# A change to a kernel

A Trainium2 kernel in raw Bass. Each change is traced through the code before it is run; then its result is given, and at the end why.

## The inputs

From the reference program:

~~~python
kernel_name = 'mk_gnn_ffn_d2_gnn_r8_5fb8da'
~~~

The reference program's inputs, by name, type and shape:

~~~text
x: float32 [6250, 256]
src: int32 [100000]
dst: int32 [100000]
L0_gnn_weight: float32 [256, 256]
L0_gnn_attn_l: float32 [4, 64]
L0_gnn_attn_r: float32 [4, 64]
L0_ffn_router_w1: float32 [256, 128]
L0_ffn_router_b1: float32 [128]
L0_ffn_router_w2: float32 [128, 6]
L0_ffn_router_b2: float32 [6]
L0_ffn_expert_w1: float32 [6, 256, 256]
L0_ffn_expert_b1: float32 [6, 256]
L0_ffn_expert_w2: float32 [6, 256, 256]
L0_ffn_expert_b2: float32 [6, 256]
L0_ffn_expert_w3: float32 [6, 256, 256]
L0_ffn_expert_b3: float32 [6, 256]
L1_gnn_W: float32 [256, 256]
L1_gnn_att_src: float32 [4, 64]
L1_gnn_att_dst: float32 [4, 64]
L1_gnn_bias: float32 [256]
L1_ffn_Wg: float32 [256, 8]
L1_ffn_bg: float32 [8]
L1_ffn_W1: float32 [8, 256, 1024]
L1_ffn_b1: float32 [8, 1024]
L1_ffn_W2: float32 [8, 1024, 256]
L1_ffn_b2: float32 [8, 256]
~~~

## The kernel

This version passes the check below. Parts that the changes do not touch are left out, as marked.

~~~python
import concourse.bass as bass
from concourse import mybir
from contextlib import ExitStack
F32 = mybir.dt.float32
I32 = mybir.dt.int32
F32R = mybir.dt.float32r
BF16 = mybir.dt.bfloat16
ALU = mybir.AluOpType
ACT = mybir.ActivationFunctionType
AX = mybir.AxisListType
P = 128
NODES, DIM = 6250, 256
EDGES = 100000
HEADS, CH = 4, 64
TILES = -(-NODES // P)
# ... lines 16 to 19 left out
KC = DIM // P
EPS = 1e-5
MT = 256
# ... lines 23 to 29 left out
NT = (2 * NODES) // MT + E1 + 2
BLANK = max(E0, E1) * CAP
DUMP = BLANK + MT
YDUMP = 2 * NODEROWS
CHUNKS = (6, 6, 5)
OFFS = (0, 6 * P, 12 * P)
SE = sum(CHUNKS) * P
GRAN = 32
NGRAN = EDGES // GRAN
# ... lines 39 to 41 left out
SEG = SE // GRAN
MAXSTEPS = -(-NGRAN // SEG)
# ... lines 44 to 46 left out
def lift(eng, sems):
    for s in sems:
        eng.sem_inc(s, 1)
def freed(eng, sem, n):
    eng.wait_ge(sem, n + 1)
class Chain:
    def __init__(self, eng, sem, base=0):
        self.eng, self.sem, self.base, self.n = eng, sem, base, 0
    def mark(self, ins):
        self.n += 1
        ins.then_inc(self.sem, 1)
    def settle(self):
        self.eng.wait_ge(self.sem, self.base + self.n)
    def link(self, ins):
        self.mark(ins)
        self.settle()
def gnn_moe(nc, out, x, src, dst, L0_gnn_weight, L0_gnn_attn_l, L0_gnn_attn_r, L0_ffn_router_w1, L0_ffn_router_b1, L0_ffn_router_w2, L0_ffn_router_b2, L0_ffn_expert_w1, L0_ffn_expert_b1, L0_ffn_expert_w2, L0_ffn_expert_b2, L0_ffn_expert_w3, L0_ffn_expert_b3, L1_gnn_W, L1_gnn_att_src, L1_gnn_att_dst, L1_gnn_bias, L1_ffn_Wg, L1_ffn_bg, L1_ffn_W1, L1_ffn_b1, L1_ffn_W2, L1_ffn_b2):
    with ExitStack() as whole:
        K = Shared()
        K.nc = nc
        def tools(stack, tag):
            def sb(name, shape, dt=F32):
                return stack.enter_context(nc.sbuf_tensor(f"{tag}_{name}", shape, dt))
            def pb(name, shape, dt=F32):
                return stack.enter_context(nc.psum_tensor(f"{tag}_{name}", shape, dt))
# ... lines 72 to 75 left out
            def sem(name, software=False):
                if software:
                    return whole.enter_context(nc.semaphore(f"{tag}_{name}"))
                if len(used) == len(bank):
                    bank.append(whole.enter_context(nc.semaphore(f"phase{(K.phase - 1) % 2}_{len(bank)}")))
                used.append(bank[len(used)])
                return used[-1]
            return sb, pb, sem
        def clear_last(eng):
            for s in K.last_used:
                eng.sem_clear(s)
        K.banks, K.phase, K.used = ([], []), 0, []
        K.clear_last = clear_last
        K.tools = tools
        sb, pb, sem = tools(whole, "g")
        def dram(name, shape, dt=F32):
            return nc.dram_tensor(name, shape, dt, kind="Internal").ap()
        K.T0 = dram("xt_ar", [TILES * P, DIM + 4])
        K.AL = dram("al", [TILES * P, 4])
        K.T1 = dram("h_as", [TILES * P, DIM + 4])
        K.XS = dram("slot_rows", [DUMP + 2 * P, WIDE])
        K.YS = dram("expert_out", [YDUMP + (max(E0, E1) + 1) * MT, DIM])
        K.SRCP = dram("src_padded", [EDGES + SE], I32)
        K.DSTP = dram("dst_padded", [EDGES + SE])
        K.GR = dram("granule_range", [2, NGRAN])
        K.RT = dram("tile_range", [TILES, 2])
        K.X = sb("x", [P, TILES, DIM])
        K.ident = sb("ident", [P, P])
        K.iota = sb("iota", [P, 512])
        K.pid = sb("pid", [P, 1])
        K.valid = sb("valid", [P, 1])
        K.valids = sb("valids", [P, TILES, 1])
        K.dump = sb("dump", [P, TILES, 2])
        K.vneg = sb("vneg", [P, 1])
        K.eps = sb("eps", [P, 1])
        K.tri = sb("tri", [P, P], BF16)
        K.ones = sb("ones", [P, P], BF16)
        K.onesf = sb("onesf", [P, max(TILES, NT)])
        K.POS = sb("slot_of", [P, TILES, 2], I32)
        K.WT = sb("weight_of", [P, TILES, 2])
        K.TE = sb("slot_tiles", [P, NT, 6], I32)
# ... lines 117 to 122 stand in the diff
        setup(K, src, dst)
        project(K, "a0", "load", x=x, gat_weights=(L0_gnn_weight, L0_gnn_attn_r, L0_gnn_attn_l))
        project(K, "a1", "attn0", router=(L0_ffn_router_w1, L0_ffn_router_b1, L0_ffn_router_w2, L0_ffn_router_b2))
        experts(K, "e0", E0, L0_ffn_expert_w1, L0_ffn_expert_b1, H0, ACT.Relu,
                L0_ffn_expert_w2, L0_ffn_expert_b2, L0_ffn_expert_w3, L0_ffn_expert_b3)
# ... lines 128 to 132 left out
def setup(K, src, dst):
    nc = K.nc
    with ExitStack() as stack:
        sb, pb, sem = K.tools(stack, "s")
# ... lines 137 to 144 left out
        loaded = sem("loaded")
        dst_in = sem("dst_in")
        ready = sem("ready")
        stored = sem("stored")
        with nc.Block() as block:
            @block.gpsimd
            def _(gp):
                for n, (t, pat) in enumerate(((K.iota, [[1, 512]]), (K.pid, [[1, 1]]))):
                    nc.gpsimd.iota(t[:, :], pattern=pat, base=0, channel_multiplier=n,
                                   allow_small_or_imprecise_dtypes=True).then_inc(made, 1)
                nc.gpsimd.memset(K.ident[:, :], 0.0).then_inc(made, 1)
                nc.gpsimd.memset(K.ones[:, :], 1.0).then_inc(made, 1)
                gp.wait_ge(made, 4)
                nc.gpsimd.affine_select(out=K.ident[:, :], in_=K.ident[:, :], compare_op=ALU.not_equal, fill=1.0,
                                        base=0, pattern=[[-1, P]], channel_multiplier=1).then_inc(made, 1)
                nc.gpsimd.affine_select(out=K.tri[:, :], in_=K.ones[:, :], compare_op=ALU.is_gt, fill=0.0,
                                        base=0, pattern=[[1, P]], channel_multiplier=-1).then_inc(made, 1)
            @block.vector
            def _(v):
# ... lines 164 to 189 left out
            def _(sp):
                sp.dma_start(dload[:, :], dst.rearrange("(p e) -> p e", p=EROWS)).then_inc(dst_in, 16)
                full = (TILES - 1) * P
                sp.wait_ge(ready, 6)
                for t, s in ((K.dstI, dst), (K.srcI, src)):
                    sp.dma_start(t[:, 0:TILES - 1], s[0:full].rearrange("(t p) -> p t", p=P),
                                 allow_slow_non_contiguous=True).then_inc(loaded, 16)
                    sp.dma_start(t[0:TAIL, TILES - 1:TILES], s[full:NODES].rearrange("(p o) -> p o", o=1)).then_inc(loaded, 16)
                sp.wait_ge(loaded, 16 * 4)
                K.clear_last(sp)
            @block.scalar
            def _(act):
# ... lines 202 to 204 left out
                act.dma_start(K.SRCP[EDGES:EDGES + SE].rearrange("(p e) -> p e", p=P), padi[:, :]).then_inc(stored, 16)
                act.dma_start(K.DSTP[EDGES:EDGES + SE].rearrange("(p e) -> p e", p=P), padf[:, :]).then_inc(stored, 16)
# ... lines 207 to 210 left out
                act.dma_start(K.DSTP[0:EDGES].rearrange("(p e) -> p e", p=EROWS), dflt[:, :]).then_inc(stored, 16)
# ... lines 212 to 215 left out
class EdgeRanges:
    def __init__(self, K, sb, sem):
        self.K = K
        self.lo = sb("lo", [TILES, NGRAN])
        self.hi = sb("hi", [TILES, NGRAN])
        self.idx = sb("idx", [TILES, NGRAN])
        self.first = sb("first", [TILES, 1])
        self.last = sb("last", [TILES, 1])
# ... lines 224 to 230 stand in the diff
        self.step = sem("step")
        self.span_out = sem("span_out", software=True)
        self.row_in = sem("row_in", software=True)
    def load(self, gp):
        K = self.K
        gp.dma_start(self.lo[:, :], K.GR[0:1, :].rearrange("o g -> (o g)").partition_broadcast(TILES)).then_inc(self.ranges_in, 16)
        gp.dma_start(self.hi[:, :], K.GR[1:2, :].rearrange("o g -> (o g)").partition_broadcast(TILES)).then_inc(self.ranges_in, 16)
        K.nc.gpsimd.iota(self.idx[:, :], pattern=[[1, NGRAN]], base=0, channel_multiplier=0,
                         allow_small_or_imprecise_dtypes=True).then_inc(self.index_made, 1)
    def turn(self, gp):
        K = self.K
# ... lines 242 to 248 stand in the diff
        lo, hi, idx, first, last, span, cnt, cmp = self.lo, self.hi, self.idx, self.first, self.last, self.span, self.cnt, self.cmp
        ch = Chain(v, self.step)
        v.wait_ge(self.ranges_in, 32)
        v.wait_ge(self.index_made, 1)
        ch.link(nc.vector.tensor_scalar(first[:, :], K.pid[0:TILES, :], float(P), None, ALU.mult))
        ch.link(nc.vector.tensor_scalar(last[:, :], first[:, :], float(P - 1), None, ALU.add))
        ch.link(nc.vector.tensor_scalar(hi[:, :], hi[:, :], first[:, 0:1], None, ALU.is_ge))
        ch.link(nc.vector.scalar_tensor_tensor(hi[:, :], lo[:, :], last[:, 0:1], hi[:, :], ALU.is_le, ALU.mult))
# ... lines 257 to 266 left out
        assert ch.n == 13
    def table(self, v):
        nc, K = self.K.nc, self.K
        row, inc = self.row, self.inc
        ch = Chain(v, self.step, 13)
        v.wait_ge(self.row_in, 16)
        ch.link(nc.vector.tensor_tensor_scan(inc[0:1, :], K.onesf[0:1, 0:TILES], row[0:1, :, 1], 0.0, ALU.mult, ALU.add))
# ... lines 274 to 279 stand in the diff
        sb, pb, sem = K.tools(stack, tag)
        routed = not gat_weights
        if pre == "load":
            edges = EdgeRanges(K, sb, sem)
            x_in = sem("x_in", software=True)
        NC = DIM + 8 if gat_weights else (E0 if router else E1)
# ... lines 286 to 296 left out
        else:
            bias = sb("bias", [P, NC])
            E = NC
# ... lines 300 to 310 left out
            before = sb("before", [P, E], BF16)
# ... lines 312 to 320 left out
        if pre == "attn0":
            rows = sb("rows", [P, BODY, DIM + 4])
# ... lines 323 to 327 left out
        if pre == "combine":
            rows = sb("rows", [P, 2, BODY, DIM])
# ... lines 330 to 333 left out
        gathered = [sem(f"gathered{j}", software=True) for j in range(BODY)] if pre == "attn0" else None
# ... lines 335 to 338 left out
        chain = sem("chain")
# ... lines 340 to 352 left out
        passed = sem("passed")
# ... lines 354 to 367 left out
        lifts = (rows_used, o_ready, pT_ready, y_kept, pO_ready, yT_ready, rh_ready, og_free)
# ... lines 369 to 751 left out
                def transpose(i, j):
                    pe.wait_ge(y_ready, i * BODY + j + 1)
                    freed(pe, yT_ready, i * BODY + max(0, j - 1))
                    for k in range(KC):
                        last = nc.tensor.transpose(pT[j % 2][:, k * P:(k + 1) * P], yg[:, j, k * P:(k + 1) * P], K.ident[:, :])
                    last.then_inc(pT_ready, 1)
# ... lines 758 to 811 left out
def experts(K, tag, E, wa, ba, H, func, wm, bm, wl, bl):
    nc = K.nc
    HC = H // P
    units = HC + (H // P if wm is not None else 0)
    with ExitStack() as stack:
        sb, pb, sem = K.tools(stack, tag)
# ... lines 818 to 827 left out
        BA = sb("BA", [P, E * HC])
        BM = sb("BM", [P, E * HC]) if wm is not None else None
# ... lines 830 to 862 left out
        passed = sem("passed")
        ob_free = [sem(f"ob_free{b}") for b in range(2)]
        lifts = (xT_ready, to_ready, pH_ready, h_ready, wa_split, wm_split, wl_split, o_ready, *pX_ready, *tile_done, *ob_free) + ((l_ready,) if parted else ())
# ... lines 866 to 871 left out
        with nc.Block() as block:
# ... lines 873 to 945 left out
                def transpose(i, b):
                    pe.wait_ge(x_in[b], i * 16 + 16)
                    if not isinstance(i, int):
                        freed(pe, xT_ready, i * 2 + b - 1)
                    for s in range(SUB):
                        for k in range(KC):
                            last = nc.tensor.transpose(pX[b][:, k, s * P:(s + 1) * P], xs[b][:, s, k * P:(k + 1) * P], K.ident[:, :])
                    last.then_inc(pX_ready[b], 1)
# ... lines 954 to 1010 left out
            def _(act):
                act.wait_ge(biases_in, 16 * n_b)
                with act.Fori(0, act.snap(last_pair(act) + 1)) as i:
                    for b in range(2):
                        e = field(act, i * 2 + b, 0, E - 1)
                        freed(act, tile_done[b], i)
                        for u in range(units):
                            freed(act, pH_ready, (i * 2 + b) * units + u + 1)
                            dst, bias, c = (hT, BA, u) if u < HC else (mT, BM, u - HC)
                            at = bias[:, bass.ds(e * HC + c, 1)]
# ... lines 1021 to 1025 left out
            def _(v):
# ... lines 1027 to 1036 left out
                def split_others(i, b, u, before):
# ... lines 1038 to 1043 left out
                    at = slice(u * size, (u + 1) * size)
# ... lines 1045 to 1051 left out
                def low(i, b, following):
                    i2, b2 = (i, 1) if b == 0 else (i + 1, 0)
                    if following:
                        before = field(v, i2 * 2 + b2, 3, NT)
# ... lines 1056 to 1090 left out
                last = last_pair(v)
# ... lines 1092 to 1105 left out
                        o_out(i, b)
                        keep_to(i + 1, b)
                low_any(last, 1)
                o_out(last, 0)
                o_out(last, 1)
# ... lines 1111 to 1136 stand in the diff
                ch.link(V.scalar_tensor_tensor(adm[:, :, 4:8], adm[:, :, 4:8], 0.2, adm[:, :, 4:8], ALU.mult, ALU.max))
                ch.link(V.tensor_tensor(exs[:, :, :], AS, ADs, ALU.add))
                ch.link(V.scalar_tensor_tensor(exs[:, :, :], exs[:, :, :], 0.2, exs[:, :, :], ALU.mult, ALU.max))
                ch.link(V.tensor_tensor(exs[:, :, :], exs[:, :, :], adm[:, :, 4:8], ALU.subtract))
                V.tensor_scalar(exs[:, :, :], exs[:, :, :], 0.0, None, ALU.min).then_inc(self_z, 1)
            @block.gpsimd
            def _(gp):
                gp.wait_ge(gm_ready, 1)
                nc.gpsimd.partition_all_reduce(gt[:, :], gm[:, :], P, bass.bass_isa.ReduceOp.max).then_inc(gm_all, 1)
# ... lines 1146 to 1353 stand in the diff
        sb, pb, sem = K.tools(stack, "f")
        rows = [sb(f"rows{k}", [P, BODY, DIM]) for k in range(4)]
        rows_in = [sem(f"rows_in{b}") for b in range(2)]
        half = sem("half")
        done = sem("done")
        stored = sem("stored")
        with nc.Block() as block:
            @block.scalar
            def _(act):
                for i in range(TRIPS):
                    b = i % 2
                    if i >= 2:
                        act.wait_ge(done, (i - 1) * BODY)
                    for k in range(2):
                        a = k * NODEROWS + i * BODY * P
                        act.dma_start(rows[2 * b + k][:, :, :],
                                      K.YS[a:a + BODY * P, :].rearrange("(t p) d -> p t d", p=P)).then_inc(rows_in[b], 16)
            @block.vector
            def _(v):
                for i in range(TRIPS):
                    b = i % 2
                    v.wait_ge(rows_in[b], 32 * (i // 2 + 1))
                    for k in range(2):
                        if k:
                            v.wait_ge(half, (i + 1) * BODY)
                        for j in range(BODY):
                            t = i * BODY + j
                            nc.vector.scalar_tensor_tensor(K.X[:, t, :], rows[2 * b + k][:, j, :], K.WT[:, t, k:k + 1], K.X[:, t, :],
                                                           ALU.mult, ALU.add).then_inc(done if k else half, 1)
            @block.sync
            def _(sp):
                for i in range(TRIPS):
                    a, b = i * BODY, min((i + 1) * BODY, TILES - 1)
                    sp.wait_ge(done, (i + 1) * BODY)
                    sp.dma_start(out[a * P:b * P, :].rearrange("(t p) d -> p t d", p=P), K.X[:, a:b, :]).then_inc(stored, 16)
                sp.dma_start(out[(TILES - 1) * P:NODES, :], K.X[0:TAIL, TILES - 1, :]).then_inc(stored, 16)
                sp.wait_ge(stored, 16 * (TRIPS + 1))
                K.clear_last(sp)
# ... lines 1392 to 1410 left out
~~~

## The check

Each version is built for the chip and then run in the instruction-level simulator with its race detector on. The run must end, and the outputs must be finite and agree with the reference within bounds. A version can fail by a data race, a semaphore race, a deadlock, NaN or inf, wrong values, a read of memory that it has not written, or a refusal by the build. The simulator fills memory that was never written with NaN and refuses most reads of bytes that still belong to an earlier tile.

## Change 1, to the kernel above

~~~diff
--- before.py
+++ after.py
@@ -117,6 +117,8 @@
         K.PADS = sb("pads", [P, E1], I32)
         K.LAST = sb("last_pair", [P, 1], I32)
         K.ET = sb("edge_steps", [1, TILES, 3], I32)
+        K.FAST = sb("one_step_each", [P, 1])
+        K.GEN = sb("general_tiles", [1, 1], I32)
         K.AD = sb("as_ad", [P, TILES, 8])
         K.dstI = sb("dst_first", [P, TILES], I32)
         K.srcI = sb("src_first", [P, TILES], I32)
@@ -224,7 +226,8 @@
         self.span = sb("span", [TILES, 2])
         self.cnt = sb("cnt", [TILES, 1])
         self.cmp = sb("cmp", [TILES, MAXSTEPS])
-        self.row = sb("row", [1, TILES, 2])
+        self.row = sb("row", [P, TILES, 2])
+        self.most = sb("most", [P, 1])
         self.inc = sb("inc", [1, TILES])
         self.ranges_in = sem("ranges_in", software=True)
         self.index_made = sem("index_made")
@@ -242,7 +245,7 @@
         gp.wait_ge(self.step, 13)
         gp.dma_start(K.RT[:, :], self.span[:, :]).then_inc(self.span_out, 16)
         gp.wait_ge(self.span_out, 16)
-        gp.dma_start(self.row[0:1, :, :], K.RT.rearrange("(o t) k -> o t k", o=1)).then_inc(self.row_in, 16)
+        gp.dma_start(self.row[:, :, :], K.RT.rearrange("t k -> (t k)").partition_broadcast(P)).then_inc(self.row_in, 16)
         gp.wait_ge(self.row_in, 16)
     def spans(self, v):
         nc, K = self.K.nc, self.K
@@ -274,6 +277,9 @@
         ch.mark(nc.vector.tensor_scalar(K.ET[0:1, :, 0], row[0:1, :, 0], float(GRAN), None, ALU.mult))
         ch.mark(nc.vector.tensor_copy(K.ET[0:1, :, 1], row[0:1, :, 1]))
         ch.mark(nc.vector.tensor_tensor(K.ET[0:1, :, 2], inc[0:1, :], row[0:1, :, 1], ALU.subtract))
+        ch.link(nc.vector.tensor_reduce(self.most[:, :], row[:, :, 1], AX.X, ALU.max))
+        ch.link(nc.vector.tensor_scalar(K.FAST[:, :], self.most[:, :], 1.5, None, ALU.is_lt))
+        ch.mark(nc.vector.tensor_scalar(K.GEN[:, :], K.FAST[0:1, :], -float(TILES), float(TILES), ALU.mult, ALU.add))
 def project(K, tag, pre, x=None, gat_weights=None, router=None, gate=None):
     nc = K.nc
     with ExitStack() as stack:
@@ -1111,26 +1117,42 @@
 def attention(K, bias_in):
     nc = K.nc
     J = range(len(CHUNKS))
+    NJ = len(CHUNKS)
+    CH_ALL = sum(CHUNKS)
+    FIRST = [sum(CHUNKS[:j]) for j in J]
+    HALVES = [(j, a, z) for j in J for a, z in ((0, 3), (3, CHUNKS[j]))]
     with ExitStack() as stack:
         sb, pb, sem = K.tools(stack, "at")
         gm = sb("gm", [P, HEADS])
         gt = sb("gt", [P, HEADS])
         adm = sb("adm", [P, TILES, 8])
         exs = sb("exs", [P, TILES, HEADS])
+        pIds = pb("pIds", [P, 512])
+        TI = pIds[:, 0:P]
+        exp_self = pIds[:, P:P + TILES * HEADS].rearrange("p (t h) -> p t h", h=HEADS)
+        bias = sb("bias", [P, DIM])
+        GB = sb("general_bias", [P, DIM])
         pm = sem("pm")
         gm_ready = sem("gm_ready")
         gm_all = sem("gm_all")
         self_z = sem("self_z")
+        bias_ld = sem("bias_ld")
         with nc.Block() as block:
+            @block.sync
+            def _(sp):
+                sp.dma_start(GB[:, :], bias_in.partition_broadcast(P)).then_inc(bias_ld, 16)
             @block.vector
             def _(v):
                 V = nc.vector
                 ch = Chain(v, pm)
                 AS, ADs = K.AD[:, :, 0:4], K.AD[:, :, 4:8]
+                ch.mark(V.tensor_scalar(TI, K.iota[:, 0:P], 0.0, None, ALU.add))
                 ch.mark(V.tensor_reduce(gm[:, :].rearrange("p (h o) -> p h o", o=1),
                                         K.AD[:, 0:TILES - 1, 0:4].rearrange("p t h -> p h t"), AX.X, ALU.max))
                 ch.link(V.tensor_scalar(gt[:, :], K.AD[:, TILES - 1, 0:4], K.vneg[:, 0:1], None, ALU.add))
                 V.tensor_tensor(gm[:, :], gm[:, :], gt[:, :], ALU.max).then_inc(gm_ready, 1)
+                v.wait_ge(bias_ld, 16)
+                ch.mark(V.tensor_scalar(bias[:, :], GB[:, :], K.FAST[:, 0:1], None, ALU.mult))
                 v.wait_ge(gm_all, 1)
                 ch.link(V.tensor_copy(adm[:, :, 0:4], ADs))
                 ch.link(V.tensor_tensor(adm[:, :, 4:8], ADs, gt[:, :].rearrange("p (o h) -> p o h", o=1).to_broadcast([P, TILES, HEADS]), ALU.add))
@@ -1146,208 +1168,350 @@
             @block.scalar
             def _(act):
                 act.wait_ge(self_z, 1)
-                nc.scalar.activation(exs[:, :, :], exs[:, :, :], ACT.Exp)
-        idx = [sb(f"idx{j}", [P, CHUNKS[j]], I32) for j in J]
-        dcol = [sb(f"dcol{j}", [P, CHUNKS[j]]) for j in J]
-        drow = [sb(f"drow{j}", [P, CHUNKS[j] * P]) for j in J]
+                nc.scalar.activation(exp_self, exs[:, :, :], ACT.Exp)
+        idx = [sb(f"idx{b}", [P, CH_ALL], I32) for b in range(2)]
+        dcol = [sb(f"dcol{b}", [P, CH_ALL]) for b in range(2)]
+        local = [sb(f"local{b}", [P, CH_ALL]) for b in range(2)]
+        own = [sb(f"own{b}", [P, DIM + 4]) for b in range(2)]
         G = [sb(f"G{j}", [P, CHUNKS[j], DIM + 4]) for j in J]
-        OH = [sb(f"OH{j}", [P, CHUNKS[j], P]) for j in J]
+        OH = [[sb(f"OH{b}_{j}", [P, CHUNKS[j], P]) for j in J] for b in range(2)]
         OT = [sb(f"OT{j}", [P, CHUNKS[j], P]) for j in J]
         Z = [sb(f"Z{j}", [P, CHUNKS[j], HEADS]) for j in J]
-        own = sb("own", [P, DIM + 4])
-        cur = sb("cur", [P, 8])
-        TI = sb("TI", [P, P])
-        TP = sb("TP", [P, 1])
         ACC = sb("ACC", [P, DIM + 4])
-        bias = sb("bias", [P, DIM])
         res = sb("res", [P, DIM])
         rec = sb("rec", [P, HEADS])
-        pAd = [pb(f"pAd{j}", [P, 512]) for j in J]
-        pAgg = pb("pAgg", [P, 512])
-        bias_ld = sem("bias_ld")
-        init = sem("init")
-        src_in = [sem(f"src_in{j}") for j in J]
-        dst_in = [sem(f"dst_in{j}") for j in J]
+        pAd = [pb(f"pAd{b}", [P, 512]) for b in range(2)]
+        pAgg = [pb(f"pAgg{b}", [P, 512]) for b in range(2)]
+        pExs = pb("pExs", [P, 512])
+        pEx = [pExs[:, FIRST[j] * HEADS:(FIRST[j] + CHUNKS[j]) * HEADS] for j in J]
+        pTr = [pb(f"pTr{h}", [P, 512]) for h in range(2)]
+        idx_in = [sem(f"idx_in{b}") for b in range(2)]
+        dst_in = [sem(f"dst_in{b}") for b in range(2)]
+        own_in = [sem(f"own_in{b}") for b in range(2)]
+        own_used = sem("own_used")
         gathered = [sem(f"gathered{j}", software=True) for j in J]
-        onehots = [sem(f"onehots{j}") for j in J]
-        agg_done = [sem(f"agg_done{j}") for j in J]
-        own_in = sem("own_in")
-        own_used = sem("own_used")
-        cur_ready = sem("cur_ready")
+        localized = sem("localized")
+        onehots = sem("onehots")
+        turned = sem("turned")
+        ot_ready = sem("ot_ready")
         ad_ready = sem("ad_ready")
-        scored = [sem(f"scored{j}") for j in J]
+        scored = sem("scored")
         ex_ready = sem("ex_ready")
         msg_ready = sem("msg_ready")
-        acc_done = sem("acc_done")
+        agg_done = sem("agg_done")
+        acc_read = sem("acc_read")
         chain = sem("chain")
-        passed = sem("passed")
-        NJ = len(CHUNKS)
-        lifts = (own_used, acc_done, *scored, *onehots, *agg_done)
-        START, STEP, END = 3, 3 * NJ, 5
-        def tile_steps(eng, t):
-            at = slice(t, t + 1) if isinstance(t, int) else bass.ds(t, 1)
-            n = eng.value_load(K.ET[0:1, at, 1:2].rearrange("o a b -> o (a b)"), min_val=1, max_val=MAXSTEPS)
-            s0 = eng.value_load(K.ET[0:1, at, 2:3].rearrange("o a b -> o (a b)"), min_val=0, max_val=TILES * MAXSTEPS)
-            return n, s0
+        def after(eng, s, n):
+            if n > 0:
+                eng.wait_ge(s, n)
         with nc.Block() as block:
             @block.sync
             def _(sp):
-                sp.dma_start(bias[:, :], bias_in.partition_broadcast(P)).then_inc(bias_ld, 16)
-                with sp.Fori(0, TILES) as t:
-                    n, s0 = tile_steps(sp, t)
-                    base = sp.value_load(K.ET[0:1, bass.ds(t, 1), 0:1].rearrange("o a b -> o (a b)"), min_val=0, max_val=EDGES - GRAN)
-                    r0 = sp.snap(t * P)
-                    freed(sp, own_used, t)
-                    sp.dma_start(own[:, :], K.T1[bass.ds(r0, P), :]).then_inc(own_in, 16)
-                    with sp.Fori(0, n) as g:
-                        s = sp.snap(s0 + g)
-                        e0 = nc.s_assert_within(sp.snap(base + g * SE), 0, EDGES, skip_runtime_bounds_check_because=
-                                                "a step begins before its tile's last edge, and SE edges of padding follow the last")
-                        at = [sp.snap(e0 + OFFS[j]) for j in J]
-                        for j in J:
-                            ne = CHUNKS[j] * P
-                            freed(sp, scored[j], s)
-                            sp.dma_start(idx[j][:, :], K.SRCP[bass.ds(at[j], ne)].rearrange("(p c) -> p c", p=P)).then_inc(src_in[j], 16)
-                            freed(sp, onehots[j], s)
-                            sp.dma_start(dcol[j][:, :], K.DSTP[bass.ds(at[j], ne)].rearrange("(p c) -> p c", p=P)).then_inc(dst_in[j], 16)
-                            sp.dma_start(drow[j][:, :], K.DSTP[bass.ds(at[j], ne)].partition_broadcast(P)).then_inc(dst_in[j], 16)
-                K.clear_last(sp)
+                for t in range(TILES):
+                    b, n = t % 2, 16 * (t // 2 + 1)
+                    e0 = sp.value_load(K.ET[0:1, t:t + 1, 0:1].rearrange("o a b -> o (a b)"), min_val=0, max_val=EDGES - GRAN)
+                    after(sp, scored, NJ * (t - 1))
+                    sp.dma_start(idx[b][:, :], K.SRCP[bass.ds(e0, SE)].rearrange("(p c) -> p c", p=P)).then_inc(idx_in[b], 16)
+                    after(sp, localized, t - 1)
+                    sp.dma_start(dcol[b][:, :], K.DSTP[bass.ds(e0, SE)].rearrange("(p c) -> p c", p=P)).then_inc(dst_in[b], 16)
+                    after(sp, own_used, t - 1)
+                    sp.dma_start(own[b][:, :], K.T1[t * P:(t + 1) * P, :]).then_inc(own_in[b], 16)
             @block.gpsimd
             def _(gp):
-                lift(gp, lifts)
-                n, s0 = tile_steps(gp, TILES - 1)
-                with gp.Fori(0, gp.snap(s0 + n)) as s:
+                for t in range(TILES):
+                    b = t % 2
+                    gp.wait_ge(idx_in[b], 16 * (t // 2 + 1))
                     for j in J:
-                        gp.wait_ge(src_in[j], s * 16 + 16)
-                        freed(gp, agg_done[j], s)
-                        gp.sem_inc(passed, 1)
+                        after(gp, agg_done, NJ * (t - 1) + j + 1)
                         for c in range(CHUNKS[j]):
                             gp.indirect_dma_start(G[j][:, c, :], None, K.T1,
-                                                  bass.IndirectOffsetOnAxis(ap=idx[j][:, c:c + 1], axis=0)).then_inc(gathered[j], 16)
+                                                  bass.IndirectOffsetOnAxis(ap=idx[b][:, FIRST[j] + c:FIRST[j] + c + 1], axis=0)).then_inc(gathered[j], 16)
             @block.vector
             def _(v):
                 V = nc.vector
-                def one_hots(s, j):
+                ch = Chain(v, chain)
+                def localize(t):
+                    b = t % 2
+                    v.wait_ge(dst_in[b], 16 * (t // 2 + 1))
+                    after(v, onehots, NJ * (t - 1))
+                    V.tensor_scalar(local[b][:, :], dcol[b][:, :], float(-P * t), None, ALU.add).then_inc(localized, 1)
+                    v.wait_ge(localized, t + 1)
+                def one_hots(t, j):
                     c = CHUNKS[j]
-                    v.wait_ge(dst_in[j], s * 32 + 32)
-                    freed(v, agg_done[j], s)
-                    V.tensor_tensor(OH[j][:, :, :], dcol[j][:, :].rearrange("p (c o) -> p c o", o=1).to_broadcast([P, c, P]),
-                                    TI[:, :].rearrange("p (o n) -> p o n", o=1).to_broadcast([P, c, P]), ALU.is_equal)
-                    V.tensor_scalar(OT[j][:, :, :], drow[j][:, :].rearrange("n (p c) -> n c p", c=c), TP[:, 0:1], None,
-                                    ALU.is_equal).then_inc(onehots[j], 1)
-                def scores(ch, s, j):
+                    after(v, agg_done, NJ * (t - 2) + j + 1)
+                    at = local[t % 2][:, FIRST[j]:FIRST[j] + c].rearrange("p (c o) -> p c o", o=1).to_broadcast([P, c, P])
+                    V.tensor_tensor(OH[t % 2][j][:, :, :], at, TI.rearrange("p (o n) -> p o n", o=1).to_broadcast([P, c, P]),
+                                    ALU.is_equal).then_inc(onehots, 1)
+                def scores(t, j):
                     c = CHUNKS[j]
-                    v.wait_ge(gathered[j], s * (16 * c) + 16 * c)
-                    v.wait_ge(ad_ready, s * NJ + j + 1)
-                    ad = pAd[j][:, 0:8 * c].rearrange("p (c k) -> p c k", k=8)
+                    v.wait_ge(gathered[j], (t + 1) * (16 * c))
+                    v.wait_ge(ad_ready, NJ * t + j + 1)
+                    ad = pAd[t % 2][:, 8 * FIRST[j]:8 * (FIRST[j] + c)].rearrange("p (c k) -> p c k", k=8)
                     ch.link(V.tensor_tensor(Z[j][:, :, :], G[j][:, :, DIM:DIM + 4], ad[:, :, 0:4], ALU.add))
                     ch.link(V.scalar_tensor_tensor(Z[j][:, :, :], Z[j][:, :, :], 0.2, Z[j][:, :, :], ALU.mult, ALU.max))
                     ch.link(V.tensor_tensor(Z[j][:, :, :], Z[j][:, :, :], ad[:, :, 4:8], ALU.subtract))
-                    V.tensor_scalar(Z[j][:, :, :], Z[j][:, :, :], 0.0, None, ALU.min).then_inc(scored[j], 1)
-                def weigh(s, j):
+                    V.tensor_scalar(Z[j][:, :, :], Z[j][:, :, :], 0.0, None, ALU.min).then_inc(scored, 1)
+                def weigh(t, j):
                     c = CHUNKS[j]
-                    v.wait_ge(ex_ready, s * NJ + j + 1)
+                    v.wait_ge(ex_ready, NJ * t + j + 1)
                     rows = G[j][:, :, 0:DIM].rearrange("p c (h k) -> p c h k", h=HEADS)
-                    ex = G[j][:, :, DIM:DIM + 4].rearrange("p c (h o) -> p c h o", o=1).to_broadcast([P, c, HEADS, CH])
+                    ex = pEx[j].rearrange("p (c h o) -> p c h o", h=HEADS, o=1).to_broadcast([P, c, HEADS, CH])
                     V.tensor_tensor(rows, rows, ex, ALU.mult).then_inc(msg_ready, 1)
-                def first_group(ch, s):
-                    one_hots(s, 0)
-                    one_hots(s, 1)
-                    scores(ch, s, 0)
-                    weigh(s, 0)
-                def other_groups(ch, s):
-                    one_hots(s, 2)
-                    scores(ch, s, 1)
-                    weigh(s, 1)
-                    scores(ch, s, 2)
-                    weigh(s, 2)
-                def absorb(s):
-                    freed(v, agg_done[NJ - 1], s)
-                    V.tensor_tensor(ACC[:, :], ACC[:, :], pAgg[:, 0:DIM + 4], ALU.add).then_inc(acc_done, 1)
-                    freed(v, acc_done, s)
-                def finalize(ch, t):
+                def finalize(t):
+                    b = t % 2
+                    v.wait_ge(own_in[b], 16 * (t // 2 + 1))
+                    V.tensor_tensor(ACC[:, 0:DIM].rearrange("p (h k) -> p h k", h=HEADS),
+                                    own[b][:, 0:DIM].rearrange("p (h k) -> p h k", h=HEADS),
+                                    exp_self[:, t, :].rearrange("p (h o) -> p h o", o=1).to_broadcast([P, HEADS, CH]), ALU.mult).then_inc(own_used, 1)
+                    ch.link(V.tensor_copy(ACC[:, DIM:DIM + 4], exp_self[:, t, :]))
+                    v.wait_ge(own_used, t + 1)
+                    v.wait_ge(agg_done, NJ * (t + 1))
+                    V.tensor_tensor(ACC[:, :], ACC[:, :], pAgg[b][:, 0:DIM + 4], ALU.add).then_inc(acc_read, 1)
+                    v.wait_ge(acc_read, t + 1)
                     ch.link(V.tensor_scalar(rec[:, :], ACC[:, DIM:DIM + 4], 1e-30, None, ALU.add))
                     ch.link(V.reciprocal(rec[:, :], rec[:, :]))
+                    ch.link(V.tensor_scalar(rec[:, :], rec[:, :], K.FAST[:, 0:1], None, ALU.mult))
                     ch.link(V.tensor_tensor(res[:, :].rearrange("p (h k) -> p h k", h=HEADS),
                                             ACC[:, 0:DIM].rearrange("p (h k) -> p h k", h=HEADS),
                                             rec[:, :].rearrange("p (h o) -> p h o", o=1).to_broadcast([P, HEADS, CH]), ALU.mult))
                     ch.link(V.tensor_tensor(res[:, :], res[:, :], bias[:, :], ALU.add))
-                    Xt = K.X[:, bass.ds(t, 1), :].rearrange("p o d -> p (o d)")
-                    ch.mark(V.scalar_tensor_tensor(Xt, res[:, :], 0.0, Xt, ALU.max, ALU.add))
-                def tile(t, before):
-                    n, s0 = tile_steps(v, t)
-                    ch = Chain(v, chain, t * START + before * END + s0 * STEP)
-                    ch.mark(V.tensor_scalar(TI[:, :], TI[:, :], float(P), None, ALU.add))
-                    ch.mark(V.tensor_scalar(TP[:, :], TP[:, :], float(P), None, ALU.add))
-                    V.tensor_copy(cur[:, :], adm[:, bass.ds(t, 1), :].rearrange("p o k -> p (o k)")).then_inc(cur_ready, 1)
-                    ch.settle()
-                    first_group(ch, s0)
-                    if not isinstance(t, int):
-                        absorb(s0)
-                        finalize(ch, t - 1)
-                    ex_t = exs[:, bass.ds(t, 1), :].rearrange("p o h -> p (o h)")
-                    v.wait_ge(own_in, t * 16 + 16)
-                    V.tensor_tensor(ACC[:, 0:DIM].rearrange("p (h k) -> p h k", h=HEADS),
-                                    own[:, 0:DIM].rearrange("p (h k) -> p h k", h=HEADS),
-                                    ex_t.rearrange("p (h o) -> p h o", o=1).to_broadcast([P, HEADS, CH]), ALU.mult).then_inc(own_used, 1)
-                    ch.link(V.tensor_copy(ACC[:, DIM:DIM + 4], ex_t))
-                    freed(v, own_used, t + 1)
-                    other_groups(ch, s0)
-                    assert ch.n == START + STEP + (0 if isinstance(t, int) else END)
-                    with v.If(n > 1):
-                        with v.Fori(1, n) as g:
-                            s = v.snap(s0 + g)
-                            cs = Chain(v, chain, (t + 1) * START + t * END + s * STEP)
-                            first_group(cs, s)
-                            absorb(s)
-                            other_groups(cs, s)
-                            assert cs.n == STEP
-                V.tensor_scalar(TI[:, :], K.iota[:, 0:P], -float(P), None, ALU.add).then_inc(init, 1)
-                V.tensor_scalar(TP[:, :], K.pid[:, :], -float(P), None, ALU.add).then_inc(init, 1)
-                v.wait_ge(init, 2)
-                v.wait_ge(bias_ld, 16)
-                tile(0, 0)
-                with v.Fori(1, TILES) as t:
-                    tile(t, t - 1)
-                n, s0 = tile_steps(v, TILES - 1)
-                s = v.snap(s0 + n)
-                absorb(s)
-                ch = Chain(v, chain, TILES * START + (TILES - 1) * END + s * STEP)
-                finalize(ch, TILES - 1)
+                    ch.link(V.scalar_tensor_tensor(K.X[:, t, :], res[:, :], 0.0, K.X[:, t, :], ALU.max, ALU.add))
+                localize(0)
+                for j in J:
+                    one_hots(0, j)
+                for t in range(TILES):
+                    more = t + 1 < TILES
+                    if more:
+                        localize(t + 1)
+                        one_hots(t + 1, 0)
+                        one_hots(t + 1, 1)
+                    scores(t, 0)
+                    weigh(t, 0)
+                    if t:
+                        finalize(t - 1)
+                    if more:
+                        one_hots(t + 1, 2)
+                    scores(t, 1)
+                    weigh(t, 1)
+                    scores(t, 2)
+                    weigh(t, 2)
+                finalize(TILES - 1)
             @block.scalar
             def _(act):
-                n, s0 = tile_steps(act, TILES - 1)
-                with act.Fori(0, act.snap(s0 + n)) as s:
+                def keep_turned(t, j):
+                    for h in range(2):
+                        k = t * len(HALVES) + 2 * j + h
+                        _, a, z = HALVES[2 * j + h]
+                        act.wait_ge(turned, k + 1)
+                        nc.scalar.activation(OT[j][:, a:z, :].rearrange("n c p -> n (c p)"), pTr[h][:, 0:(z - a) * P],
+                                             ACT.Copy).then_inc(ot_ready, 1)
+                def exps(t, j):
+                    act.wait_ge(scored, NJ * t + j + 1)
+                    nc.scalar.activation(G[j][:, :, DIM:DIM + 4], Z[j][:, :, :], ACT.Exp)
+                    nc.scalar.activation(pEx[j].rearrange("p (c h) -> p c h", h=HEADS), Z[j][:, :, :], ACT.Exp).then_inc(ex_ready, 1)
+                for j in J:
+                    keep_turned(0, j)
+                for t in range(TILES):
                     for j in J:
-                        freed(act, scored[j], s + 1)
-                        nc.scalar.activation(G[j][:, :, DIM:DIM + 4], Z[j][:, :, :], ACT.Exp).then_inc(ex_ready, 1)
+                        if t + 1 < TILES:
+                            keep_turned(t + 1, j)
+                        exps(t, j)
             @block.tensor
             def _(pe):
-                def destinations(s, j):
-                    freed(pe, onehots[j], s + 1)
-                    freed(pe, scored[j], s)
+                def turn(t, j):
+                    pe.wait_ge(onehots, NJ * t + j + 1)
+                    for h in range(2):
+                        k = t * len(HALVES) + 2 * j + h
+                        _, a, z = HALVES[2 * j + h]
+                        after(pe, ot_ready, k - 1)
+                        for c in range(a, z):
+                            last = nc.tensor.transpose(pTr[h][:, (c - a) * P:(c - a + 1) * P], OH[t % 2][j][:, c, :], K.ident[:, :])
+                        last.then_inc(turned, 1)
+                def destinations(t, j):
+                    pe.wait_ge(ot_ready, t * len(HALVES) + 2 * j + 2)
+                    if j == 0:
+                        after(pe, scored, NJ * (t - 1))
                     for c in range(CHUNKS[j]):
-                        last = nc.tensor.matmul(pAd[j][:, 8 * c:8 * c + 8], OT[j][:, c, :], cur[:, :], start=True, stop=True)
+                        k = FIRST[j] + c
+                        last = nc.tensor.matmul(pAd[t % 2][:, 8 * k:8 * k + 8], OT[j][:, c, :], adm[:, t, :], start=True, stop=True)
                     last.then_inc(ad_ready, 1)
-                def aggregate(s, j):
-                    pe.wait_ge(msg_ready, s * NJ + j + 1)
+                def aggregate(t, j):
+                    pe.wait_ge(msg_ready, NJ * t + j + 1)
+                    if j == 0:
+                        after(pe, acc_read, t - 1)
                     for c in range(CHUNKS[j]):
-                        last = nc.tensor.matmul(pAgg[:, 0:DIM + 4], OH[j][:, c, :], G[j][:, c, :],
+                        last = nc.tensor.matmul(pAgg[t % 2][:, 0:DIM + 4], OH[t % 2][j][:, c, :], G[j][:, c, :],
                                                 start=(j == 0 and c == 0), stop=(j == NJ - 1 and c == CHUNKS[j] - 1))
-                    last.then_inc(agg_done[j], 1)
-                with pe.Fori(0, TILES) as t:
-                    n, s0 = tile_steps(pe, t)
-                    pe.wait_ge(cur_ready, t + 1)
-                    pe.sem_inc(passed, 1)
-                    with pe.Fori(0, n) as g:
-                        s = pe.snap(s0 + g)
-                        destinations(s, 0)
-                        destinations(s, 1)
-                        freed(pe, acc_done, s)
-                        aggregate(s, 0)
-                        destinations(s, 2)
-                        aggregate(s, 1)
-                        aggregate(s, 2)
+                    last.then_inc(agg_done, 1)
+                for j in J:
+                    turn(0, j)
+                for t in range(TILES):
+                    for j in J:
+                        destinations(t, j)
+                    for j in J:
+                        if t + 1 < TILES:
+                            turn(t + 1, j)
+                        aggregate(t, j)
+        loaded = sem("loaded")
+        got = [sem(f"got{j}", software=True) for j in J]
+        hot = sem("hot")
+        flipped = sem("flipped")
+        flip_kept = sem("flip_kept")
+        looked_up = sem("looked_up")
+        rated = sem("rated")
+        weights_made = sem("weights_made")
+        weighed = sem("weighed")
+        summed = sem("summed")
+        absorbed = sem("absorbed")
+        order = sem("order")
+        passed = sem("passed")
+        base = sb("base", [P, 1])
+        def general_steps(eng, t):
+            at = bass.ds(t, 1)
+            n = eng.value_load(K.ET[0:1, at, 1:2].rearrange("o a b -> o (a b)"), min_val=1, max_val=MAXSTEPS)
+            s0 = eng.value_load(K.ET[0:1, at, 2:3].rearrange("o a b -> o (a b)"), min_val=0, max_val=TILES * MAXSTEPS)
+            return n, s0
+        def general_tiles(eng):
+            return eng.value_load(K.GEN[0:1, 0:1], min_val=0, max_val=TILES)
+        with nc.Block() as block:
+            @block.sync
+            def _(sp):
+                m = general_tiles(sp)
+                with sp.If(m > 0):
+                    with sp.Fori(0, m) as t:
+                        n, s0 = general_steps(sp, t)
+                        first = sp.value_load(K.ET[0:1, bass.ds(t, 1), 0:1].rearrange("o a b -> o (a b)"), min_val=0, max_val=EDGES - GRAN)
+                        r0 = sp.snap(t * P)
+                        with sp.Fori(0, n) as g:
+                            s = sp.snap(s0 + g)
+                            e0 = nc.s_assert_within(sp.snap(first + g * SE), 0, EDGES, skip_runtime_bounds_check_because=
+                                                    "a step begins before its tile's last edge, and SE edges of padding follow the last")
+                            freed(sp, absorbed, s)
+                            sp.dma_start(idx[0][:, :], K.SRCP[bass.ds(e0, SE)].rearrange("(p c) -> p c", p=P)).then_inc(loaded, 16)
+                            sp.dma_start(dcol[0][:, :], K.DSTP[bass.ds(e0, SE)].rearrange("(p c) -> p c", p=P)).then_inc(loaded, 16)
+                            sp.dma_start(own[0][:, :], K.T1[bass.ds(r0, P), :]).then_inc(loaded, 16)
+                K.clear_last(sp)
+            @block.gpsimd
+            def _(gp):
+                lift(gp, (absorbed, flip_kept))
+                m = general_tiles(gp)
+                with gp.If(m > 0):
+                    with gp.Fori(0, m) as t:
+                        n, s0 = general_steps(gp, t)
+                        with gp.Fori(0, n) as g:
+                            s = gp.snap(s0 + g)
+                            gp.wait_ge(loaded, s * 48 + 48)
+                            gp.sem_inc(passed, 1)
+                            for j in J:
+                                for c in range(CHUNKS[j]):
+                                    gp.indirect_dma_start(G[j][:, c, :], None, K.T1,
+                                                          bass.IndirectOffsetOnAxis(ap=idx[0][:, FIRST[j] + c:FIRST[j] + c + 1], axis=0)).then_inc(got[j], 16)
+            @block.vector
+            def _(v):
+                V = nc.vector
+                STEP, TILE = 1 + 3 * NJ + 1, 2 + 5
+                def step(ch, s):
+                    v.wait_ge(loaded, s * 48 + 48)
+                    ch.link(V.tensor_scalar(local[0][:, :], dcol[0][:, :], base[:, 0:1], None, ALU.subtract))
+                    for j in J:
+                        c = CHUNKS[j]
+                        at = local[0][:, FIRST[j]:FIRST[j] + c].rearrange("p (c o) -> p c o", o=1).to_broadcast([P, c, P])
+                        V.tensor_tensor(OH[0][j][:, :, :], at, TI.rearrange("p (o n) -> p o n", o=1).to_broadcast([P, c, P]),
+                                        ALU.is_equal).then_inc(hot, 1)
+                    for j in J:
+                        c = CHUNKS[j]
+                        v.wait_ge(got[j], s * (16 * c) + 16 * c)
+                        v.wait_ge(looked_up, s + 1)
+                        ad = pAd[0][:, 8 * FIRST[j]:8 * (FIRST[j] + c)].rearrange("p (c k) -> p c k", k=8)
+                        ch.link(V.tensor_tensor(Z[j][:, :, :], G[j][:, :, DIM:DIM + 4], ad[:, :, 0:4], ALU.add))
+                        ch.link(V.scalar_tensor_tensor(Z[j][:, :, :], Z[j][:, :, :], 0.2, Z[j][:, :, :], ALU.mult, ALU.max))
+                        ch.link(V.tensor_tensor(Z[j][:, :, :], Z[j][:, :, :], ad[:, :, 4:8], ALU.subtract))
+                        V.tensor_scalar(Z[j][:, :, :], Z[j][:, :, :], 0.0, None, ALU.min).then_inc(rated, 1)
+                    for j in J:
+                        c = CHUNKS[j]
+                        v.wait_ge(weights_made, s * NJ + NJ)
+                        rows = G[j][:, :, 0:DIM].rearrange("p c (h k) -> p c h k", h=HEADS)
+                        ex = pEx[j].rearrange("p (c h o) -> p c h o", h=HEADS, o=1).to_broadcast([P, c, HEADS, CH])
+                        V.tensor_tensor(rows, rows, ex, ALU.mult).then_inc(weighed, 1)
+                    v.wait_ge(summed, s + 1)
+                    ch.mark(V.tensor_tensor(ACC[:, :], ACC[:, :], pAgg[0][:, 0:DIM + 4], ALU.add))
+                    ch.settle()
+                    v.sem_inc(absorbed, 1)
+                m = general_tiles(v)
+                with v.If(m > 0):
+                    V.memset(base[:, :], -float(P)).then_inc(order, 1)
+                    with v.Fori(0, m) as t:
+                        n, s0 = general_steps(v, t)
+                        ch = Chain(v, order, t * TILE + s0 * STEP + 1)
+                        ch.settle()
+                        ch.link(V.tensor_scalar(base[:, :], base[:, :], float(P), None, ALU.add))
+                        v.wait_ge(loaded, s0 * 48 + 48)
+                        ex_t = exp_self[:, bass.ds(t, 1), :].rearrange("p o h -> p (o h)")
+                        V.tensor_tensor(ACC[:, 0:DIM].rearrange("p (h k) -> p h k", h=HEADS),
+                                        own[0][:, 0:DIM].rearrange("p (h k) -> p h k", h=HEADS),
+                                        ex_t.rearrange("p (h o) -> p h o", o=1).to_broadcast([P, HEADS, CH]), ALU.mult)
+                        ch.link(V.tensor_copy(ACC[:, DIM:DIM + 4], ex_t))
+                        assert ch.n == 2
+                        v.sem_inc(passed, 1)
+                        with v.Fori(0, n) as g:
+                            s = v.snap(s0 + g)
+                            cs = Chain(v, order, t * TILE + s * STEP + 3)
+                            step(cs, s)
+                            assert cs.n == STEP
+                        ce = Chain(v, order, t * TILE + (s0 + n) * STEP + 3)
+                        ce.link(V.tensor_scalar(rec[:, :], ACC[:, DIM:DIM + 4], 1e-30, None, ALU.add))
+                        ce.link(V.reciprocal(rec[:, :], rec[:, :]))
+                        ce.link(V.tensor_tensor(res[:, :].rearrange("p (h k) -> p h k", h=HEADS),
+                                                ACC[:, 0:DIM].rearrange("p (h k) -> p h k", h=HEADS),
+                                                rec[:, :].rearrange("p (h o) -> p h o", o=1).to_broadcast([P, HEADS, CH]), ALU.mult))
+                        ce.link(V.tensor_tensor(res[:, :], res[:, :], GB[:, :], ALU.add))
+                        Xt = K.X[:, bass.ds(t, 1), :].rearrange("p o d -> p (o d)")
+                        ce.link(V.scalar_tensor_tensor(Xt, res[:, :], 0.0, Xt, ALU.max, ALU.add))
+                        assert ch.n + ce.n == TILE
+            @block.scalar
+            def _(act):
+                m = general_tiles(act)
+                with act.If(m > 0):
+                    with act.Fori(0, m) as t:
+                        n, s0 = general_steps(act, t)
+                        with act.Fori(0, n) as g:
+                            s = act.snap(s0 + g)
+                            for k, (j, a, z) in enumerate(HALVES):
+                                act.wait_ge(flipped, s * len(HALVES) + (k + 1))
+                                nc.scalar.activation(OT[j][:, a:z, :].rearrange("n c p -> n (c p)"), pTr[k % 2][:, 0:(z - a) * P],
+                                                     ACT.Copy).then_inc(flip_kept, 1)
+                            for j in J:
+                                act.wait_ge(rated, s * NJ + NJ)
+                                nc.scalar.activation(G[j][:, :, DIM:DIM + 4], Z[j][:, :, :], ACT.Exp)
+                                nc.scalar.activation(pEx[j].rearrange("p (c h) -> p c h", h=HEADS), Z[j][:, :, :],
+                                                     ACT.Exp).then_inc(weights_made, 1)
+            @block.tensor
+            def _(pe):
+                m = general_tiles(pe)
+                with pe.If(m > 0):
+                    with pe.Fori(0, m) as t:
+                        n, s0 = general_steps(pe, t)
+                        with pe.Fori(0, n) as g:
+                            s = pe.snap(s0 + g)
+                            for k, (j, a, z) in enumerate(HALVES):
+                                pe.wait_ge(hot, s * NJ + (j + 1))
+                                freed(pe, flip_kept, s * len(HALVES) + max(0, k - 1))
+                                for c in range(a, z):
+                                    last = nc.tensor.transpose(pTr[k % 2][:, (c - a) * P:(c - a + 1) * P], OH[0][j][:, c, :], K.ident[:, :])
+                                last.then_inc(flipped, 1)
+                            freed(pe, flip_kept, s * len(HALVES) + len(HALVES))
+                            for j in J:
+                                for c in range(CHUNKS[j]):
+                                    k = FIRST[j] + c
+                                    last = nc.tensor.matmul(pAd[0][:, 8 * k:8 * k + 8], OT[j][:, c, :],
+                                                            adm[:, bass.ds(t, 1), :].rearrange("p o k -> p (o k)"), start=True, stop=True)
+                            last.then_inc(looked_up, 1)
+                            pe.wait_ge(weighed, s * NJ + NJ)
+                            for j in J:
+                                for c in range(CHUNKS[j]):
+                                    last = nc.tensor.matmul(pAgg[0][:, 0:DIM + 4], OH[0][j][:, c, :], G[j][:, c, :],
+                                                            start=(j == 0 and c == 0), stop=(j == NJ - 1 and c == CHUNKS[j] - 1))
+                            last.then_inc(summed, 1)
 def finish(K, out):
     nc = K.nc
     with ExitStack() as stack:
~~~

### Trace

1. Hunks in order.
- New `K.FAST` [P,1] and `K.GEN` [1,1] I32.
- `row` widens to P partitions, `most` is new, and the `K.RT` reload becomes a broadcast.
- `table` gains a reduce, a compare and the `K.GEN` write.
- The first attention block moves `TI` and `exp_self` into PSUM `pIds`, and loads `GB` and a scaled `bias`.
- The second block becomes 49 unrolled trips of one 2176-edge step. `OH`, `idx`, `dcol`, `own`, `pAd` and `pAgg` are paired, `OT` comes from PE transposes, and `pExs` is new.
- A third block runs the old looped form only if `K.GEN` > 0. `K.clear_last(sp)` moves there.

2. Does the flag have a writer before each reader? `row` arrives on all partitions, and `table` waits `row_in` 16 before reading. `most`, then `FAST`, are linked; `GEN` = -49·FAST + 49, so 0 or 49. The other readers sit in `attention`'s blocks, all of them later. The RT source is [P,98] against a [P,49,2] destination: equal counts and equal order, though whether the builder accepts unequal ranks is not printed.

3. PSUM count: `pIds` 1, `pAd` 2, `pAgg` 2, `pExs` 1, `pTr` 2, which is 8 of 8 banks. `exp_self` ends at column 128+196=324 and a half in `pTr` at 384, so each fits. SBUF loses `drow` (8704 B) and gains a second `OH` (8704 B) plus about 2 KB.

4. Operand legality. The Trainium skill's PSUM page allows a VectorE instruction one PSUM tensor input. `one_hots` has `TI` only; `weigh` has `pEx` only; `finalize` has `exp_self` in two ops and `pAgg` in another; `scores` has `pAd`. GpSimd touches no PSUM in `attention`: `gm`, `gt`, `idx` and `G` are all SBUF. All PSUM writes are fp32.

5. First block: can ACT write `exp_self` while VectorE writes `TI` in the same bank? `TI` is marked on `pm`; the next `ch.link` settles that count, and `self_z` follows several links. ACT waits `self_z` 1. Closed. `gt` is rewritten by GpSimd only after `gm_ready`, behind VectorE's read.

6. Fast path, SP. At t=0 and 1 no reuse wait applies. At t=2, slot 0: `scored` 3 means tile 0's scores ran, so its gathers had read `idx[0]`; `localized` 1 frees `dcol[0]`; `own_used` 1 frees `own[0]`. At t=48: `scored` 141, `localized` 47, `own_used` 47, all for tile 46. Each slot semaphore has one DMA in flight. `e0` at most EDGES-32 plus 2176 stays inside `SRCP`.

7. Is there a cycle? Trip t=1 on VectorE: `localize(2)` needs `dcol` of tile 2, behind SP's `scored` 3 and `localized` 1, both met. `one_hots(2,0)` needs `agg_done` 1. `scores(1,0)` needs `ad_ready` 4, after `aggregate(0,2)` on PE, whose `msg_ready` 3 is already issued. `finalize(0)` needs `agg_done` 3, ahead of `destinations(1,0)`. ACT does `keep_turned(2,0)` before `exps(1,0)`: it needs `turned` 14, PE's `turn(2,0)` after `destinations(1,*)`, waiting `onehots` 7, which precedes `scores(1,0)`. `one_hots(2,2)` precedes `scores(1,1)`, so `turn(2,2)` can run. No cycle; the last trip drops the look-ahead on all three engines alike.

8. Buffer reuse. `OT[j]` for t+1 is written after `turned`, which PE raises after `destinations(t,*)`. `pTr[h]` for half k waits `ot_ready` k-1, which covers half k-2. `G[j]` for t waits `agg_done` 3(t-1)+j+1. `pAgg[t%2]` waits `acc_read` t-1, covering `finalize(t-2)`. `Z[j]` is rewritten only after `weigh` waited `ex_ready`.

9. Bank sharing in `pExs`: can ACT write `pEx[1]` while VectorE reads `pEx[0]`? `exps(t,1)` waits `scored` 3t+2, raised behind `weigh(t,0)` with three settled links between. Closed by program order on VectorE.

10. Bank sharing in `pAd[t%2]`. `scores(t,0)` waits `ad_ready, NJ * t + j + 1`, that is 3t+1, while PE goes on to `destinations(t,1)` and `(t,2)` in the same bank at columns 48 to 135. No semaphore orders those writes against that read. The bytes are disjoint, so no value is lost by overlap of data. The PSUM page makes simultaneous access to a bank and quadrant a collision, so this is an exposure. Does it meet in time? `scores(t,0)` also waits six gathers into `G[0]`, queued behind the previous tile's eleven for `G[1]` and `G[2]`. At t≥1 the `OT` for tile t was finished during tile t-1, so the 17 short lookups run together after `aggregate(t-1,2)`, likely finishing earlier. At t=0 the lookups follow six ACT copies while the gathers follow an index load. The overlap is possible but not certain; this stays open.

11. Values. If FAST is 1, each tile has one step and `pAgg` holds the whole sum. If 0, `rec` and `bias` are multiplied by zero, so `res` is 0 and X is unchanged; ACC stays finite, because scores are clamped at 0 and foreign edges match no column.

12. General path counts. `memset` gives `order` 1; per tile 2+5=7; per step 1+9+1=11. At t=0, s0=0: settle at 1, step base 3, `ce` base 14 for n=1, tile end 19; t=1 settles at 7+11+1=19. It agrees. `base` goes -128, then 0. `loaded` adds 48 a step and the next load waits `absorbed`. The lifts of `absorbed` and `flip_kept` come before any other increment can occur, because those depend on waits the lifts meet. `pAd` is read only after `looked_up`, which covers all chunks. The unmarked `own` product is followed by a linked instruction on the same engine.

13. `clear_last` still runs once in the phase, on the other bank's semaphores. SP's 49 unrolled `value_load` calls need registers; how many the builder keeps live is not printed.

14. Weighing. Counts, reuse and fallback close. The riskiest new access is the `pAd` read in `scores(t,0)` beside PE's later lookups: disjoint columns, held apart in practice by `v.wait_ge(gathered[j], (t + 1) * (16 * c))` rather than by an ordering semaphore. A bank conflict is the leading failure, with a build refusal behind it. The forecast is a pass with substantial doubt.

Verdict before the run: it passes the check (chance of passing: 58 in 100).

### Result

The version failed with a data race.

~~~text
PsumBankConflict: PSUM bank conflict (core 0): DVE READ(at_pAd0) and the earlier PE WRITE(at_pAd0) both use PSUM bank 1, partitions 0-31, and nothing orders them: the earlier instruction is PE instruction #1558 and engine DVE is only synchronized with PE instructions through #1549.
Prior Instruction I-12989 :  PE Matmult out=[dt.float32@at_pAd0_set+112:[[512, 128], [1, 8]]] in=[dt.float32@at_adm_set:[[392, 128], [1, 8]], dt.float32@at_OT2_set+256:[[640, 128], [1, 128]]] start_tensor_calc=True stop_tensor_calc=True tile_size=(128, 128) tile_position=(0, 0) 
Current Instruction I-8849 : DVE TensorTensor wait:S[phase0_16]>=1 out=[dt.float32@at_Z0_set:[[24, 128], [1, 24]]] in=[dt.float32@at_G0_set+256:[[1560, 128], [260, 6], [1, 4]], dt.float32@at_pAd0_set:[[512, 128], [8, 6], [1, 4]]] op=AluOpType.add  update:S[phase0_22]++1
~~~

## Trying a fix

Step 10 found it. PE #1558 writes column 112, chunk 14 of `destinations(0,2)`; the DVE read of `at_pAd0` into `at_Z0` waits only for `phase0_16` at 1, which covers PE #1549, chunk 5. The read must wait for all three lookup groups.

~~~diff
--- before.py
+++ after.py
@@ -1246,5 +1246,5 @@
                     c = CHUNKS[j]
                     v.wait_ge(gathered[j], (t + 1) * (16 * c))
-                    v.wait_ge(ad_ready, NJ * t + j + 1)
+                    v.wait_ge(ad_ready, NJ * (t + 1))
                     ad = pAd[t % 2][:, 8 * FIRST[j]:8 * (FIRST[j] + c)].rearrange("p (c k) -> p c k", k=8)
                     ch.link(V.tensor_tensor(Z[j][:, :, :], G[j][:, :, DIM:DIM + 4], ad[:, :, 0:4], ALU.add))
~~~

All of tile t's `pAd` writes now precede its first read, and the next tile uses the other bank. No cycle appears: the lookups need `OT` copies fed by one-hots issued before `scores(t, 0)`, and their bank reuse waits only for tile t-2. `pAgg`, `pTr` and `pExs` recount as ordered, and the general path already waits for every lookup. A fault later in the long unrolled run may still have been hidden. Chance of passing: 85 in 100.

The patched version passed the check.

The pass confirms that waiting for all three lookup groups orders this bank, and no later fault showed; the patched version was not run on a chip. The patch cures the fault. It gives up the overlap of `scores(t, 0)` with PE's later lookups. One bank for each chunk's lookups would keep that overlap, but step 3 counts all 8 banks as taken.

## Why change 1 failed

The rule comes from the message, and the Trainium skill's PSUM page agrees: two engines on one bank and quadrant must be ordered, even at disjoint columns. Before the change, `pAd = [pb(f"pAd{j}", [P, 512]) for j in J]` gave each chunk its own bank, so a wait for that chunk alone was enough.

On a chip, the page reports error 1004 and wrong reads when such accesses coincide. Whether they coincide here was not run.

The trace in hindsight. Step 10 found the exact pair and wrote "No semaphore orders those writes against that read." It then asked "Does it meet in time?" and left the point open on guessed gather latency. Step 14 called the accesses "held apart in practice" by the `gathered` wait and forecast a pass.

That wait concerns DMAs into `G[j]`; through `agg_done` it reaches back to PE's aggregates of the tile before, but it orders none of PE's lookups for tile t. The check runs a race detector, so a missing order between this read and those writes, on one bank and quadrant, suffices, whatever the likely timing. Step 10's own count of `ad_ready` settles it: 3t+1 is reached after chunk 0, with eleven matmuls into the bank still free to run.

Step 9 tested the same pattern in `pExs` and closed it by a real order, which is what the accesses in step 10 lacked.

To carry over. When a change merges per-chunk PSUM tiles into one bank, check that every write of another engine into that bank and quadrant, not just into the reader's own columns, is ordered either before the read or after it. A wait on an unrelated DMA or a likely latency is not such an order.
